# A change to a kernel

A Trainium2 kernel in raw Bass. Each change is traced through the code before it is run; then its result is given, and at the end why.

## The inputs

From the reference program:

~~~python
kernel_name = 'mk_xattn_ffn_d4_seqx_r8_1718f1'
~~~

The reference program's inputs, by name, type and shape:

~~~text
x: float32 [16, 128, 128]
ctx_1024: float32 [16, 128, 128]
L0_xattn_Wq: float32 [128, 128]
L0_xattn_Wkv: float32 [128, 256]
L0_xattn_Wproj: float32 [128, 128]
L0_xattn_q_gamma: float32 [8]
L0_xattn_k_gamma: float32 [8]
L0_ffn_weight: float32 [128, 128]
L0_ffn_ln_gamma: float32 [128]
L0_ffn_ln_beta: float32 [128]
L1_xattn_Wq: float32 [128, 8]
L1_xattn_bq: float32 [8]
L1_xattn_Wout: float32 [128, 128]
L1_xattn_bout: float32 [128]
L1_ffn_cn_w1: float32 [128, 128]
L1_ffn_cn_b1: float32 [128]
L1_ffn_cn_w2: float32 [128, 64]
L1_ffn_cn_b2: float32 [64]
L1_ffn_cn_w3: float32 [64, 32]
L1_ffn_cn_b3: float32 [32]
L1_ffn_cn_w4: float32 [32, 1]
L1_ffn_cn_b4: float32 [1]
L1_ffn_gc_w1: float32 [128, 64]
L1_ffn_gc_b1: float32 [64]
L1_ffn_gc_w2: float32 [64, 32]
L1_ffn_gc_b2: float32 [32]
L1_ffn_gc_w3: float32 [32, 1]
L1_ffn_gc_b3: float32 [1]
L1_ffn_adaptive_range: float32 [1]
L2_xattn_Wq: float32 [128, 128]
L2_xattn_bq: float32 [128]
L2_xattn_Wk: float32 [128, 128]
L2_xattn_bk: float32 [128]
L2_xattn_Wv: float32 [128, 128]
L2_xattn_bv: float32 [128]
L2_xattn_Wo: float32 [128, 128]
L2_xattn_bo: float32 [128]
L2_ffn_w1s: float32 [128, 512]
L2_ffn_w2s: float32 [128, 512]
L2_ffn_w3s: float32 [512, 128]
L2_ffn_W1: float32 [8, 128, 512]
L2_ffn_W2: float32 [8, 128, 512]
L2_ffn_W3: float32 [8, 512, 128]
L2_ffn_Wg: float32 [128, 8]
L3_xattn_Wq: float32 [128, 128]
L3_xattn_bq: float32 [128]
L3_xattn_Wk: float32 [128, 128]
L3_xattn_bk: float32 [128]
L3_xattn_Wv: float32 [128, 128]
L3_xattn_bv: float32 [128]
L3_xattn_Wo: float32 [128, 128]
L3_xattn_bo: float32 [128]
L3_ffn_w1: float32 [512, 128]
L3_ffn_b1: float32 [512]
L3_ffn_w2: float32 [128, 512]
L3_ffn_b2: float32 [128]
~~~

## The kernel

This version passes the check below. Parts that the changes do not touch are left out, as marked.

~~~python
from contextlib import ExitStack
import numpy as np
import concourse.bass as bass
from concourse import mybir
ALU = mybir.AluOpType
ACT = mybir.ActivationFunctionType
AX = mybir.AxisListType
F32 = mybir.dt.float32
BF16 = mybir.dt.bfloat16
I32 = mybir.dt.int32
U32 = mybir.dt.uint32
P = 128
B = 16
H, HD = 16, 8
CB = 4
NC = B // CB
CW = CB * P
# ... lines 18 to 23 left out
FK = FF // P
NX = B + NE - 1
NT = B + NX
T1 = B // 2
# ... lines 28 to 34 stand in the diff
def past(n):
    return n + 1 + LEAD
def past_dma(n, dmas=1):
    return 16 * dmas * (n + 1 + LEAD)
class Chain:
    def __init__(self, eng, sem):
        self.eng, self.sem, self.done = eng, sem, 0
        self.it, self.per, self.at = None, 0, 0
    def step(self, ins):
        ins.then_inc(self.sem, 1)
        self.at += 1
        self.eng.wait_ge(self.sem, self.count())
# ... lines 47 to 57 left out
def make_constants():
    c = {}
    eye = np.eye(P, dtype=np.float32)
    p = np.arange(P)
    c["ident"] = eye
    half, d, place = p // 64, (p % 64) // 8, p % 8
# ... lines 64 to 71 stand in the diff
        for pair in range(2):
            for part in range(2):
                selr[64 * h + 2 * pair + part, pair, :] = 1.0
    c["selr"] = selr.reshape(P, 2 * P)
# ... lines 76 to 80 left out
    for to, fr, s in ((0, 2, 1), (1, 3, -1), (2, 0, -1), (3, 1, 1)):
# ... lines 82 to 84 left out
    c["before"] = (p[:, None] < p[None, :]).astype(np.float32)
    c["first"] = np.broadcast_to(NE - np.arange(NE, dtype=np.float32), (P, NE))
    c["tile_rows"] = np.broadcast_to(P * np.arange(B, dtype=np.float32), (P, B))
    c["tile_no"] = np.broadcast_to(np.arange(NX, dtype=np.float32), (P, NX))
# ... lines 89 to 95 stand in the diff
ST_FFN0, ST_CORR, ST_TWIST, ST_MOE, ST_BIT = 1, 2, 3, 5, 7
K_TOP = int(2 * np.log(256))
# ... lines 98 to 108 left out
def build_program(nc, I, out):
    with ExitStack() as ctx:
        def sb(name, shape, dt=F32):
            return ctx.enter_context(nc.sbuf_tensor(name, shape, dt))
        def sem(name):
            return ctx.enter_context(nc.semaphore(name))
# ... lines 115 to 119 left out
        bank = [t[:, u, :] for t in (score_ps, *prob_ps, chain_ps) for u in range(2)]
        x_sb = sb("x_sb", [P, B, P])
        cst = sb("cst", [P, sum(CWIDTH)])
        C = {}
# ... lines 124 to 127 left out
        ident = C["ident"]
# ... lines 129 to 137 left out
        xT = sb("xT", [P, 2, CW])
        ctx_in = sb("ctx_in", [P, 2, CB, P])
        wraw = sb("wraw", [P, 12, P])
        wq = sb("wq", [P, 3, P])
        wk = sb("wk", [P, 3, P])
        wvo3 = sb("wvo3", [P, 2, P])
        colraw = sb("colraw", [P, 8])
# ... lines 145 to 151 stand in the diff
        negm = sb("negm", [P, 2, 2, 8])
        mpad = sb("mpad", [P, 2, GH, P], BF16)
        maxrows = sb("maxrows", [P, GH * P], BF16)
        selb = sb("selb", [P, 2, P], BF16)
        probs = sb("probs", [P, 2, 2 * GH * P])
# ... lines 157 to 162 stand in the diff
        rs1 = sb("rs1", [P, B])
        lnrow = sb("lnrow", [P, 2, P])
# ... lines 165 to 168 left out
        ones_sq = sb("ones_sq", [P, P])
        mean_sq = sb("mean_sq", [P, P])
        w_c = sb("w_c", [P, HD])
        bq_c = sb("bq_c", [P, HD])
# ... lines 173 to 175 left out
        k1 = sb("k1", [P, P])
# ... lines 177 to 192 left out
        rn = tws
        bvb = mm2
# ... lines 195 to 205 left out
        ctxT = spare_slot(4).rearrange("p (c n) -> p c n", c=NC)
# ... lines 207 to 215 left out
        xs = sb("xs", [P, 2, P])
# ... lines 217 to 237 left out
        qk_dram = [dram(f"qk_parts{l}", [2, NC, 2, 3, P // 2, CW], BF16) for l in range(3)]
        v_dram = [dram(f"v_rows{l}", [NC, P, CB * (H // 2) * VW]) for l in range(3)]
        s_cst, s_cst2 = sem("s_cst"), sem("s_cst2")
        s_x = [sem(f"s_x{c}") for c in range(NC)]
# ... lines 242 to 248 stand in the diff
            s = sem(name)
            s_lead.append((s, per))
# ... lines 251 to 257 stand in the diff
        s_vb = [item(f"s_vb{l}") for l in range(3)]
        s_vst = [item(f"s_vst{u}", 16) for u in range(4)]
        s_stk = [sem(f"s_stk{c}") for c in range(NC)]
        s_stk0 = [sem(f"s_stk_first{c}") for c in range(NC)]
        s_sc, s_max, s_mparts, s_mtp, s_mt = item("s_sc"), item("s_max"), item("s_mparts"), item("s_mtp"), item("s_mt")
        s_xb, s_pad = sem("s_xb"), sem("s_pad")
        s_mhi, s_rden = item("s_mhi"), item("s_rden")
        s_oc, s_or = item("s_oc"), item("s_or")
        s_st, s_exp, s_av, s_norm = item("s_st"), item("s_exp"), item("s_av"), item("s_norm")
        s_atp, s_atc, s_y, s_xup = item("s_atp"), item("s_atc"), item("s_y"), item("s_xup")
        s_done = sem("s_done")
        s_out = sem("s_out")
        s_rp = item("s_rp")
        s_k1p, s_k1 = item("s_k1p"), item("s_k1")
        s_pe1, s_dve1, s_act1 = sem("s_pe1"), sem("s_dve1"), sem("s_act1")
        s_skew = sem("s_skew")
        s_w5e = sem("s_w5e")
        s_w5, s_w7, s_zero = sem("s_w5"), sem("s_w7"), sem("s_zero")
        s_rows, s_scat = sem("s_rows"), sem("s_scat")
        s_gath = [sem(f"s_gath{c}") for c in range(NC)]
# ... lines 278 to 284 left out
        s_bclip = sem("s_bit_clip")
        s_w1 = sem("s_w1")
        s_c1, s_g1, s_c2, s_g2, s_c3, s_g3, s_c4, s_g4, s_cyc, s_twp, s_tws = (
            item(f"s_tw_{k}") for k in ("p1", "g1", "p2", "g2", "p3", "g3", "p4", "g4", "cyc", "twp", "tws"))
        s_dve = sem("s_dve")
        s_sp = sem("s_sp")
        block = ctx.enter_context(nc.Block())
        loads0, loads = [], []
        xcols = xall[:].rearrange("p b t -> p (b t)")
        CN = {1: w_cn[:, 0:P], 2: w_cn[:, P:P + 64], 3: w_cn[0:64, P + 64:P + 96], 4: w_cn[0:32, P + 96:2 * P + 96]}
        GC = {1: w_gc[:, 0:64], 2: w_gc[0:64, 64:96], 3: w_gc[0:32, 96:96 + P]}
        def col(name):
            return I[name].rearrange("(p a) -> p a", a=1)
        def row(name):
            return I[name].rearrange("(a n) -> a n", a=1)
        wsrc = [I["L0_xattn_Wq"], I["L0_xattn_Wkv"][:, 0:P], I["L0_xattn_Wkv"][:, P:2 * P], I["L0_xattn_Wproj"]]
        for l in (1, 2):
# ... lines 302 to 308 stand in the diff
                      (colraw[:, 5 + l:6 + l], col(f"{ATT[l]}_bv")),
                      (borow[:, l, :], row(f"{ATT[l]}_bo").broadcast_to([P, P]))]
        loads += [(w_c[:], I["L1_xattn_Wq"]), (bq_c[:], row("L1_xattn_bq").broadcast_to([P, HD]))]
        loads_mid = [(w_f0[:], I["L0_ffn_weight"]),
              (lnrow[:, 0, :], row("L0_ffn_ln_gamma").broadcast_to([P, P])),
              (lnrow[:, 1, :], row("L0_ffn_ln_beta").broadcast_to([P, P])),
              (wout_c[:], I["L1_xattn_Wout"]), (bout_c[:], row("L1_xattn_bout").broadcast_to([P, P]))]
        loads1 = [(CN[1], I["L1_ffn_cn_w1"]), (CN[2], I["L1_ffn_cn_w2"]), (CN[3], I["L1_ffn_cn_w3"]),
# ... lines 317 to 334 left out
        loads7 = [(wb[:, 0, :].rearrange("p (k d) -> p k d", k=FK), w3rows(I["L3_ffn_w1"])), (wb[:, 1, :], I["L3_ffn_w2"]),
                  (b1row[:], row("L3_ffn_b1").broadcast_to([P, FF])), (b2row[:], row("L3_ffn_b2").broadcast_to([P, P]))]
        def wv(l):
            return wraw[:, 4 * l + 2, :] if l < 2 else wvo3[:, 0, :]
        def wo(l):
            return wraw[:, 4 * l + 3, :] if l < 2 else wvo3[:, 1, :]
        RMS_JOBS = 2 * NC
        K_JOBS = 2 * NC
        def job_late(c, l):
            return RMS_JOBS + 2 * c + l - 1
        def qjob(l, c):
            return RMS_JOBS + K_JOBS + (l - 1) * NC + c
        def vjob(l, c):
            return c if l == 0 else NC + 2 * c + l - 1
        def tjob(st, c):
            return 2 * c + 1 if st == 0 else NC * (1 + st) + c
        def proj(n):
            return bank[4 + n % 2][:]
# ... lines 353 to 377 stand in the diff
            for half in range(2):
                sp.dma_start(dst[half].rearrange("s p n -> p s n"), parts[64 * half:64 * half + 64, u]).then_inc(s_stored[u], 16)
        def of_rms(m):
# ... lines 381 to 405 stand in the diff
            act.activation(ms[:, m % 2, :], ms[:, m % 2, :], ACT.Sqrt, bias=eps6[:, 0:1]).then_inc(s_root, 1)
        def dve_meansq(dve, m):
            dve.wait_ge(s_sq, past(m))
            dve.tensor_reduce(ms[:, m % 2, :], sq[:].rearrange("p (g l d) -> p (g l) d", g=8, d=HD), AX.X, ALU.add).then_inc(s_ms, 1)
        def dve_normed(dve, ch, m):
            inv = ms[:, m % 2, :]
# ... lines 412 to 418 stand in the diff
            pe.wait_ge(s_ctx[c % 2], 16 * (c // 2 + 1))
            pe.wait_ge(s_xT, past(2 * c - 2))
            for k in range(CB):
                mm = pe.transpose(bank[0][:, k * P:(k + 1) * P], ctx_in[:, c % 2, k, :], ident)
            mm.then_inc(s_tr, 1)
        def pe_x_columns(pe, c):
            pe.wait_ge(s_xn, past(c))
            pe.wait_ge(s_xT, past(2 * c - 1))
            for k in range(CB):
                mm = pe.transpose(bank[1][:, k * P:(k + 1) * P], xn[:, c % 2, k, :], ident)
            mm.then_inc(s_tr, 1)
        def act_prep_columns(act, t):
            c = t // 2
            act.wait_ge(s_tr, past(t))
# ... lines 433 to 465 stand in the diff
            sp.dma_start(v_dram[l][c], v_out[:, v % 4].rearrange("p a w -> p (a w)")).then_inc(s_vst[v % 4], 16)
        def values_stored(sp, v):
            sp.wait_ge(s_vst[v % 4], past_dma(v // 4))
        STK_DMAS = 13
        def sp_load(sp, l, c, w, sem=None):
            slot = (q_slot, k_slot)[w][c]
            for half in range(2):
                for turn, s0 in enumerate(((0, 1, 0), (0, 0, 1))[w]):
                    r0 = 64 * half + 16 * turn
                    sp.dma_start(slot[r0:r0 + 16].rearrange("p h b t -> p (h b t)"),
                                 qk_dram[l][w, c, half, s0:s0 + 2].rearrange("s (d h) n -> (s d) (h n)", h=8)
                                 ).then_inc(sem or s_stk[c], 16)
        def sp_load_values(sp, l, c):
            sp.dma_start(v_in[:, c % 2].rearrange("p a w -> p (a w)"), v_dram[l][c]).then_inc(s_stk[c], 16)
# ... lines 480 to 523 left out
        def pe_values(pe, l, b, pair):
            n = B * l + b
            pe.wait_ge(s_exp, past(2 * n + pair))
            if pair == 0:
                pe.wait_ge(s_xup, past(upd(ST_ATT[l], max(b - 2, -1))))
# ... lines 529 to 534 left out
            mm.then_inc(s_av, 1)
        def pe_rows_of_heads(pe, l, b):
            n = B * l + b
            pe.wait_ge(s_oc, past(n))
            for g in range(2):
                mm = pe.transpose(chain_of(n)[:, (2 + g) * P:(3 + g) * P], o_sb[:, n % 2, g * P:(g + 1) * P], ident)
            mm.then_inc(s_or, 1)
        def pe_attT(pe, l, b):
            n = B * l + b
            pe.wait_ge(s_norm, past(n))
            pe.transpose(chain_of(n)[:, 0:P], att[:, n % 2, :], ident).then_inc(s_atp, 1)
        def pe_outproj(pe, l, b):
            n = B * l + b
            pe.wait_ge(s_atc, past(n))
            pe.matmul(chain_of(n)[:, P:2 * P], attT[:, n % 2, :], wo(l), start=True, stop=True).then_inc(s_y, 1)
        def dve_max(dve, l, b, pair):
            n = B * l + b
# ... lines 552 to 559 left out
        def dve_maxlo(dve, l, b):
            n = B * l + b
            dve.wait_ge(s_mhi, past(n))
            dve.tensor_tensor(max_parts(n, 1), negm[:, n % 2].rearrange("p a (f j) -> p a f j", f=2), max_parts(n, 0),
                              ALU.subtract).then_inc(s_mparts, 1)
# ... lines 565 to 568 left out
        def dve_recip(dve, l, b):
            n = B * l + b
            dve.wait_ge(s_or, past(n))
            dve.reciprocal(rden[:].rearrange("p (l f) -> p l f", f=2), heads_ps(n)[:, :, :, HD]).then_inc(s_rden, 1)
# ... lines 573 to 600 left out
        def act_heads(act, l, b):
            n = B * l + b
            act.wait_ge(s_av, past(2 * n + 1))
            act.wait_ge(s_or, past(n - 2))
            act.activation(o_sb[:, n % 2, :], chain_of(n)[:, 0:2 * P], ACT.Copy).then_inc(s_oc, 1)
        def act_attT(act, l, b):
# ... lines 607 to 609 left out
            act.activation(attT[:, n % 2, :], chain_of(n)[:, 0:P], ACT.Copy).then_inc(s_atc, 1)
        def act_maxima(act, l, b):
# ... lines 612 to 614 left out
            act.activation(maxrows[:], prob_ps[0][:, 0, 0:GH * P // 2].bitcast(BF16), ACT.Copy).then_inc(s_mt, 1)
        def act_exp(act, l, b, pair):
            n = B * l + b
            act.wait_ge(s_st, past(2 * (2 * n + pair) + 1))
            act.wait_ge(s_av, past(2 * (n - 1) + pair))
            act.activation(probs[:, pair, :], prob_ps[pair][:].rearrange("p f n -> p (f n)"), ACT.Exp,
                           scale=float(1 / np.sqrt(HD))).then_inc(s_exp, 1)
# ... lines 622 to 649 stand in the diff
                stored(sp, qjob(l, c))
                sp_load(sp, l, c, 0)
        def batches(i):
            return [i + k if 0 <= i + k < B else None for k in (-2, -1, 0, 1)]
# ... lines 654 to 666 stand in the diff
                if one is not None:
# ... lines 668 to 686 left out
        def attention_dve(dve, ch, l):
# ... lines 688 to 695 stand in the diff
                if ahead is not None:
# ... lines 697 to 722 left out
        def attention_sp(sp, l):
            def left(c):
                sp.wait_ge(s_av, past(2 * (B * l + c * CB + CB - 1) + 1))
# ... lines 726 to 738 stand in the diff
            cs = slice(c * CB, (c + 1) * CB)
# ... lines 740 to 746 left out
        def dve_rows(dve, st, c):
            u = c % 2
            rstd_ready(dve, norm(st), c)
            dve.wait_ge(s_tr, past(tjob(st, c - 2) if st == 0 else tjob(st, c) - 2))
# ... lines 751 to 755 left out
        def pe_columns(pe, t, u, src):
            pe.wait_ge(s_xn, past(t - NC))
            pe.wait_ge(s_xT, past(t - 2))
# ... lines 759 to 761 left out
        def act_columns(act, t, u):
            act.wait_ge(s_tr, past(t))
            act.activation(xT[:, u, :], bank[u][:], ACT.Copy).then_inc(s_xT, 1)
# ... lines 765 to 773 left out
        def dve_update_chunk(dve, ch, st, c, rp, scale=None):
# ... lines 775 to 782 left out
            ins.then_inc(s_xup, CB)
            dve.wait_ge(s_xup, past(upd(st, c * CB + CB - 1)))
# ... lines 785 to 787 left out
        def over(row, n):
            return row.unsqueeze(1).broadcast_to([P, n, row.shape[1]])
        def ffn0_dve(dve, ch):
            st = ST_FFN0
            dve.wait_ge(s_wmid, 16 * len(loads_mid))
# ... lines 793 to 798 left out
            for c in range(NC):
# ... lines 800 to 802 left out
                for k in range(CB):
                    b = c * CB + k
                    ins = dve.tensor_scalar(xall[:, b, :], x_sb[:, b, :], mv[:, b, 0:1], rs1[:, b:b + 1],
                                            ALU.subtract, ALU.mult)
                ch.step(ins)
                xc = xall[:, c * CB:(c + 1) * CB, :]
# ... lines 809 to 814 stand in the diff
            beta, gain, lo = sc[:, 3:4], sc[:, 4:5], sc[:, 5:6]
# ... lines 816 to 822 left out
            gam, to_q, to_y = sc[:, 6:7], sc[:, 7:8], sc[:, 8:9]
# ... lines 824 to 828 left out
            dve.drain().then_inc(s_dve1, 1)
            lim = float(np.float32(128.0 - 1e-5))
            def rows(c):
                dve.wait_ge(s_tr, past(tjob(st, c) - 2))
# ... lines 833 to 836 left out
                rows(c)
# ... lines 838 to 843 stand in the diff
            pe.wait_ge(s_dve1, DVE1["amax_col"])
            pe.transpose(bank[6][0:1, 0:P], sc[:, 1:2], ident).then_inc(s_pe1, 1)
# ... lines 846 to 849 left out
            for c in range(NC):
                if c + 1 < NC:
                    pe_columns(pe, tjob(ST_FFN0, c + 1), (c + 1) % 2, xn)
                pe.wait_ge(s_xup, bank_used(ST_FFN0, c))
# ... lines 854 to 858 left out
        def corr_dve(dve, ch):
# ... lines 860 to 871 left out
            ch.step(dve.drain())
# ... lines 873 to 1197 left out
            def step(j, u, turn, up, down, e=None, ahead=False):
                if up is not None:
                    pe_up(pe, j + 1, 1 - u, up, e)
                if turn is not None:
                    pe_tileT(pe, j + 2, u, turn)
                if down is not None:
                    pe_down(pe, j - 1, 1 - u, down)
                e = expert(pe, j + 2) if ahead else None
                pe_gT(pe, j, u)
                return e
# ... lines 1208 to 1347 left out
        def bit_dve(dve, ch):
# ... lines 1349 to 1379 left out
            def bias(c, k):
# ... lines 1381 to 1474 left out
        def bit_act(act):
# ... lines 1476 to 1491 left out
            for c in range(NC + 1):
                if c < NC:
                    act.wait_ge(s_tr, past(tjob(st, c)))
                    act.activation(xqT[:, c % 2, :], bank[c % 2][:, 0:CW // 2].bitcast(BF16), ACT.Copy).then_inc(s_xT, 1)
# ... lines 1496 to 1502 left out
        def bit_pool(pool):
            for c in range(NC):
                q = bq[:, c % 3]
                if c == 0:
                    pool.tensor_tensor(xall[:], x_sb[:], over(b2row[:], B), ALU.add).then_inc(s_xb, 1)
# ... lines 1508 to 1516 left out
        def _(sp):
# ... lines 1518 to 1520 left out
            for t, s in loads0[0::2]:
                sp.dma_start(t, s).then_inc(s_w0, 16)
            context(sp, 1)
# ... lines 1524 to 1531 stand in the diff
                    context(sp, c + 2)
                sp_store(sp, 2 * c, qk_dram[0][1, c])
                sp_values(sp, 0, c)
                sp_store(sp, 2 * c + 1, qk_dram[0][0, c])
# ... lines 1536 to 1558 stand in the diff
            queries_sp(sp, 2)
# ... lines 1560 to 1565 left out
            sp.wait_ge(s_w1, 16 * len(loads1))
            sp.wait_ge(s_w5, 16 * len(loads5))
            sp.wait_ge(s_w5e, 16 * len(loads5e))
            sp.wait_ge(s_w7, 16 * len(loads7))
            sp.wait_ge(s_out, 16 * NC)
        @block.gpsimd
        def _(pool):
# ... lines 1573 to 1578 left out
            pool.memset(v_out.rearrange("p u a (f w) -> p u a f w", f=3)[:, :, :, 0:3:2, HD:HD + 1], 1.0).then_inc(s_early, 1)
            for c in range(NC):
                pool_rstd_chunk(pool, 0, c)
            pool.memset(ones_row[:], 1.0).then_inc(s_const, 1)
            pool.memset(ones_sq[:], 1.0).then_inc(s_const, 1)
# ... lines 1584 to 1590 stand in the diff
                    sp_load(pool, 0, c, w, s_stk0[c])
            after_att = [norm(st) + 1 for st in ST_ATT]
            for n in range(norm(ST_BIT) + 2):
# ... lines 1594 to 1596 left out
                for l in range(3):
                    if n == norm(ST_ATT[l]):
                        if l > 0:
                            pool.wait_ge(s_xn, past(tjob(ST_ATT[l], NC - 1) - NC))
                            pool.wait_ge(s_bor, 1)
                            pool.tensor_tensor(x_sb[:], x_sb[:], over(borow[:, l, :], B), ALU.add).then_inc(s_xb, 1)
                        attention_pool(pool, l)
                        if l == 0:
                            pool.dma_start(rows_dram[T1:T2].rearrange("n t d -> t n d"), over(skew[:], NX)).then_inc(s_zero, 16)
# ... lines 1606 to 1609 left out
        def _(act):
            x_chunk(act, 0)
            for t, s in loads0[1::2]:
                act.dma_start(t, s).then_inc(s_w0, 16)
# ... lines 1614 to 1643 stand in the diff
            queries_act(act, 1)
# ... lines 1645 to 1647 left out
            attention_act(act, 2)
            bit_act(act)
# ... lines 1650 to 1716 stand in the diff
            dve.wait_ge(s_w1, 16 * len(loads1))
# ... lines 1718 to 1725 left out
            dve.drain().then_inc(s_done, 1)
        @block.tensor
# ... lines 1728 to 1769 stand in the diff
            pe.wait_ge(s_w1, 16 * len(loads1))
# ... lines 1771 to 1793 left out
~~~

## The check

Each version is built for the chip and then run in the instruction-level simulator with its race detector on. The run must end, and the outputs must be finite and agree with the reference within bounds. A version can fail by a data race, a semaphore race, a deadlock, NaN or inf, wrong values, a read of memory that it has not written, or a refusal by the build. The simulator fills memory that was never written with NaN and refuses most reads of bytes that still belong to an earlier tile. The race detector takes semaphore waits and drains, with what follows from them, as order. Queue order serves between TensorE's matmuls and transposes, except in the row-tile case below; on another engine it does not order a compute instruction's write after an earlier compute instruction's read, whatever the distance. It also counts as data races, when nothing orders them, two engines on one PSUM bank and 32-partition quadrant, reads included; two matmuls from different row tiles of one tiling mode into one bank and quadrant; and two Pool instructions in which different Q7 cores both read or both write the same 16 partitions, the cores being counted from each operand's start partition. A wait on an engine's compute instruction covers its earlier compute instructions. Most reads of SBUF or PSUM bytes last written under another tensor's name are refused, padding included.

## Change 1, to the kernel above

~~~diff
--- before.py
+++ after.py
@@ -28,7 +28,7 @@
 T2 = T1 + NX
 EPS = 1e-5
 NS = 4
-NP = 3
+NP = 4
 LEAD = 16
 def upd(st, b):
     return B * st + b
@@ -64,8 +64,6 @@
     head = 2 * place + half
     perm = np.zeros((P, P), np.float32)
     perm[head * HD + d, p] = 1.0
-    c["spread_d"] = np.zeros((P, P), np.float32)
-    c["spread_d"][d, p] = 1.0
     c["perm"] = perm
     selr = np.zeros((P, 2, P), np.float32)
     for h in range(2):
@@ -89,7 +87,7 @@
     return c
 CONSTS = make_constants()
 CORDER = list(CONSTS)
-CEARLY = 2
+CEARLY = 1
 CWIDTH = [CONSTS[k].shape[1] for k in CORDER]
 ATT = {0: "L0_xattn", 1: "L2_xattn", 2: "L3_xattn"}
 ST_ATT = (0, 4, 6)
@@ -145,7 +143,6 @@
         colbias = sb("colbias", [P, 8])
         borow = sb("borow", [P, 3, P])
         sq = sb("sq", [P, CW])
-        resid = sb("resid", [P, 2, CW])
         parts = sb("parts", [P, NP, 3, CW], BF16)
         k_own = sb("k_own", [P, 2, 8, CB, P], BF16)
         v_in = sb("v_in", [P, 2, CB * H // 2, VW])
@@ -157,6 +154,9 @@
         o_sb = sq[:].rearrange("p (u n) -> p u n", u=2)
         rden = sb("rden", [P, H])
         ms = sb("ms", [P, 2, CB * H])
+        negid = sb("negid", [P, P], BF16)
+        gam = sb("gam", [P, 2, HD])
+        wkg = sb("wkg", [P, P])
         att = sb("att", [P, 2, P])
         attT = sb("attT", [P, 2, P])
         xall = sb("xall", [P, B, P])
@@ -242,7 +242,7 @@
         s_w0, s_w, s_wmid = sem("s_w0"), sem("s_w"), sem("s_wmid")
         s_ctx = [sem("s_ctx_even"), sem("s_ctx_odd")]
         s_early, s_const = sem("s_early"), sem("s_const")
-        s_wt0, s_wprep0 = sem("s_wt0"), sem("s_wprep0")
+        s_wprep0 = sem("s_wprep0")
         s_wt, s_wprep = sem("s_wt"), sem("s_wprep")
         s_lead = []
         def item(name, per=1):
@@ -251,7 +251,7 @@
             return s
         s_var, s_rstd = item("s_var"), item("s_rstd")
         s_xn, s_tr, s_xT = item("s_xn"), item("s_tr"), item("s_xT")
-        s_proj, s_hi, s_r1, s_mid, s_lo = item("s_proj"), item("s_hi"), item("s_r1"), item("s_mid"), item("s_lo")
+        s_proj, s_hi, s_r1, s_mid, s_r2, s_lo = (item(f"s_{k}") for k in ("proj", "hi", "r1", "mid", "r2", "lo"))
         s_rr, s_sq, s_ms, s_root, s_rms = item("s_rr"), item("s_sq"), item("s_ms"), item("s_root"), item("s_rms")
         s_stored = [item(f"s_stored{k}", 32) for k in range(NP)]
         s_vp, s_bor, s_borp = item("s_vp"), sem("s_bor"), sem("s_borp")
@@ -302,7 +302,7 @@
             wsrc += [I[f"{ATT[l]}_{w}"] for w in ("Wq", "Wk", "Wv", "Wo")]
         for i, s in enumerate(wsrc):
             (loads0 if i < 3 else loads).append((wraw[:, i, :], s))
-        loads0 += [(colraw[0:HD, 0:1], col("L0_xattn_q_gamma")), (colraw[0:HD, 1:2], col("L0_xattn_k_gamma"))]
+        loads0 += [(gam[:, k, :], row(f"L0_xattn_{w}_gamma").broadcast_to([P, HD])) for k, w in enumerate("qk")]
         for l in (1, 2):
             loads += [(colraw[:, 2 * l:2 * l + 1], col(f"{ATT[l]}_bq")),
                       (colraw[:, 2 * l + 1:2 * l + 2], col(f"{ATT[l]}_bk")),
@@ -353,25 +353,27 @@
         def stored(eng, n):
             eng.wait_ge(s_stored[n % NP], past_dma(n // NP, 2))
         def pe_project(pe, n, w, xs):
-            pe.wait_ge(s_r1, past(n - 2))
+            pe.wait_ge(s_lo, past(n - 2))
             pe.matmul(proj(n), w, xs, start=True, stop=True).then_inc(s_proj, 1)
-        def act_hi(act, n, bias=0.0, scale=1.0):
+        def pe_less_hi(pe, n):
+            pe.wait_ge(s_hi, past(n))
+            pe.matmul(proj(n), negid[:], parts[:, n % NP, 1, :], start=False, stop=True, skip_group_check=True).then_inc(s_r1, 1)
+        def pe_less_mid(pe, n):
+            pe.wait_ge(s_mid, past(n))
+            pe.matmul(proj(n), negid[:], parts[:, n % NP, 0, :], start=False, stop=True, skip_group_check=True).then_inc(s_r2, 1)
+        def act_hi(act, n, bias=0.0):
             act.wait_ge(s_proj, past(n))
             stored(act, n - NP)
-            act.activation(parts[:, n % NP, 1, :], proj(n), ACT.Identity, bias=bias, scale=scale).then_inc(s_hi, 1)
-        def act_mid(act, n):
+            act.activation(parts[:, n % NP, 1, :], proj(n), ACT.Identity, bias=bias).then_inc(s_hi, 1)
+        def act_mid(act, n, bias=0.0):
             act.wait_ge(s_r1, past(n))
-            act.activation(parts[:, n % NP, 0, :], resid[:, n % 2, :], ACT.Identity).then_inc(s_mid, 1)
-        def dve_r1(dve, n, op, scalar):
-            r, hi = resid[:, n % 2, :], parts[:, n % NP, 1, :]
-            dve.wait_ge(s_lo, past(n - 2))
-            dve.wait_ge(s_hi, past(n))
-            dve.scalar_tensor_tensor(out=r, in0=proj(n), scalar=scalar, in1=hi,
-                                     op0=op, op1=ALU.subtract).then_inc(s_r1, 1)
-        def dve_lo(dve, n):
-            dve.wait_ge(s_mid, past(n))
-            dve.tensor_tensor(parts[:, n % NP, 2, :], resid[:, n % 2, :], parts[:, n % NP, 0, :],
-                              ALU.subtract).then_inc(s_lo, 1)
+            act.activation(parts[:, n % NP, 0, :], proj(n), ACT.Identity, bias=bias).then_inc(s_mid, 1)
+        def dve_mid(dve, n, bias=0.0):
+            dve.wait_ge(s_r1, past(n))
+            dve.tensor_scalar(parts[:, n % NP, 0, :], proj(n), bias, None, ALU.add).then_inc(s_mid, 1)
+        def act_lo(act, n, bias=0.0):
+            act.wait_ge(s_r2, past(n))
+            act.activation(parts[:, n % NP, 2, :], proj(n), ACT.Identity, bias=bias).then_inc(s_lo, 1)
         def sp_store(sp, n, dst):
             u = n % NP
             sp.wait_ge(s_lo, past(n))
@@ -381,25 +383,31 @@
             return m // 2, m % 2 == 0
         def grouped(t):
             return t.rearrange("p (g d l) -> p g d l", g=8, d=HD)
+        def square_ps(m):
+            return bank[6 if m % 2 == 0 else 3]
+        def normed_ps(m):
+            return bank[2 + m % 2]
         def pe_rms_rows(pe, m):
             c, is_k = of_rms(m)
             xs = ctxT[:, c, :] if is_k else xT[:, c % 2, :]
             pe.wait_ge(s_xT, past(m))
+            pe.wait_ge(s_sq, past(m - 2))
             pe.wait_ge(s_rms, past(m - 2))
-            for k in range(CB):
-                mm = pe.matmul(bank[2 + m % 2][:, k * P:(k + 1) * P], xs[:, k * P:(k + 1) * P],
-                               (wk if is_k else wq)[:, 0, :], start=True, stop=True)
+            for ps, w in ((square_ps(m), wk[:, 0, :]), (normed_ps(m), wkg[:])) if is_k else ((normed_ps(m), wq[:, 0, :]),):
+                for k in range(CB):
+                    mm = pe.matmul(ps[:, k * P:(k + 1) * P], xs[:, k * P:(k + 1) * P], w, start=True, stop=True)
             mm.then_inc(s_rr, 1)
         def pe_rms_columns(pe, m):
             pe.wait_ge(s_rms, past(m))
-            pe.wait_ge(s_r1, past(m - 2))
+            pe.wait_ge(s_lo, past(m - 2))
             for k in range(CB):
-                mm = pe.transpose(proj(m)[:, k * P:(k + 1) * P], rn[:, m % 2, k * P:(k + 1) * P], ident)
+                mm = pe.matmul(proj(m)[:, k * P:(k + 1) * P], rn[:, m % 2, k * P:(k + 1) * P], ident,
+                               start=k == 0, stop=k == CB - 1)
             mm.then_inc(s_proj, 1)
         def act_square(act, m):
             act.wait_ge(s_rr, past(m))
             act.wait_ge(s_ms, past(m - 1))
-            act.activation(sq[:].rearrange("p (g l d) -> p g d l", g=8, d=HD), grouped(bank[2 + m % 2][:]), ACT.Square,
+            act.activation(sq[:].rearrange("p (g l d) -> p g d l", g=8, d=HD), grouped(square_ps(m)[:]), ACT.Square,
                            scale=float(1 / np.sqrt(HD))).then_inc(s_sq, 1)
         def act_root(act, m):
             act.wait_ge(s_ms, past(m))
@@ -412,7 +420,7 @@
             dve.wait_ge(s_root, past(m))
             ch.step(dve.reciprocal(inv, inv))
             dve.wait_ge(s_proj, past(m - 2))
-            dve.tensor_tensor(grouped(rn[:, m % 2, :]), grouped(bank[2 + m % 2][:]),
+            dve.tensor_tensor(grouped(rn[:, m % 2, :]), grouped(normed_ps(m)[:]),
                               inv.rearrange("p (g l) -> p g l", g=8).unsqueeze(2).broadcast_to([P, 8, HD, 8]),
                               ALU.mult).then_inc(s_rms, 1)
         def pe_ctx_columns(pe, c):
@@ -433,33 +441,25 @@
             if t % 2 == 1:
                 act.wait_ge(s_rr, past(t - 4))
             act.activation(ctxT[:, c, :] if t % 2 == 0 else xT[:, c % 2, :], bank[t % 2][:], ACT.Copy).then_inc(s_xT, 1)
+        def value_ps(l):
+            return bank[6 if l == 1 else 7]
         def pe_values_rows(pe, l, c):
-            v = vjob(l, c)
-            if l == 0:
-                pe.wait_ge(s_vb[0], past(c - 2))
-            elif c > 0:
-                pe.wait_ge(s_vb[l], past(c - 1))
+            pe.wait_ge(s_vb[l], past(c - 1))
             for k in range(CB):
-                mm = pe.matmul(bank[6 + v % 2][:, k * P:(k + 1) * P], ctxT[:, c, k * P:(k + 1) * P], wv(l),
+                mm = pe.matmul(value_ps(l)[:, k * P:(k + 1) * P], ctxT[:, c, k * P:(k + 1) * P], wv(l),
                                start=True, stop=True)
             mm.then_inc(s_vp, 1)
-        def value_slots(v):
+        def value_slots(l, v):
             o = v_out[:, v % 4].rearrange("p a (h w) -> p a h w", h=3)[:, :, 0:3:2, 0:HD]
-            return o, bank[6 + v % 2][:].rearrange("p (a h d) -> p a h d", h=2, d=HD)
+            return o, value_ps(l)[:].rearrange("p (a h d) -> p a h d", h=2, d=HD)
         def value_slot_free(eng, v):
             eng.wait_ge(s_vst[v % 4], past_dma(v // 4 - 1))
         def act_values(act, l, c):
             v = vjob(l, c)
             act.wait_ge(s_vp, past(v))
             value_slot_free(act, v)
-            o, i = value_slots(v)
+            o, i = value_slots(l, v)
             act.activation(o, i, ACT.Copy).then_inc(s_vb[l], 1)
-        def dve_values(dve, l, c):
-            v = vjob(l, c)
-            dve.wait_ge(s_vp, past(v))
-            value_slot_free(dve, v)
-            o, i = value_slots(v)
-            dve.tensor_copy(o, i).then_inc(s_vb[l], 1)
         def sp_values(sp, l, c):
             v = vjob(l, c)
             sp.wait_ge(s_vb[l], past(c))
@@ -622,28 +622,101 @@
         def queries_pe(pe, l):
             pe_columns(pe, tjob(ST_ATT[l], 0), 0, xn)
             for c in range(NC):
+                pe.wait_ge(s_xT, past(tjob(ST_ATT[l], c)))
+                pe_project(pe, qjob(l, c), wq[:, l, :], xT[:, c % 2, :])
+                pe_less_hi(pe, qjob(l, c))
                 if c + 1 < NC:
                     pe_columns(pe, tjob(ST_ATT[l], c + 1), (c + 1) % 2, xn)
-                pe.wait_ge(s_xT, past(tjob(ST_ATT[l], c)))
-                pe_project(pe, qjob(l, c), wq[:, l, :], xT[:, c % 2, :])
+                pe_less_mid(pe, qjob(l, c))
         def queries_act(act, l):
             bias = colbias[:, 2 * l:2 * l + 1]
             act_columns(act, tjob(ST_ATT[l], 0), 0)
             for c in range(NC):
+                act_hi(act, qjob(l, c), bias)
                 if c + 1 < NC:
-                    if c > 0:
-                        act.wait_ge(s_proj, past(qjob(l, c - 1)))
                     act_columns(act, tjob(ST_ATT[l], c + 1), (c + 1) % 2)
-                act_hi(act, qjob(l, c), bias=bias)
-                act_mid(act, qjob(l, c))
+                act_lo(act, qjob(l, c), bias)
         def queries_dve(dve, l):
             bias = colbias[:, 2 * l:2 * l + 1]
             dve_rows(dve, ST_ATT[l], 0)
             for c in range(NC):
                 if c + 1 < NC:
                     dve_rows(dve, ST_ATT[l], c + 1)
-                dve_r1(dve, qjob(l, c), ALU.add, bias)
-                dve_lo(dve, qjob(l, c))
+                dve_mid(dve, qjob(l, c), bias)
+        def permuted(t):
+            return t.rearrange("p (l f d) -> p f d l", f=2, d=HD)
+        def by_half(t):
+            return t.rearrange("p (f d l) -> p f d l", f=2, d=HD)
+        def late_pe(pe):
+            pe.wait_ge(s_w, 16 * len(loads))
+            pe.wait_ge(s_xup, past(upd(ST_ATT[0], B - 1)))
+            for k in range(4):
+                pe.transpose(bank[6][:, k * P:(k + 1) * P], wraw[:, 8 + k, :], ident)
+            pe.matmul(bank[7][:, 2:6], C["perm"], colraw[:, 2:6], start=True, stop=True).then_inc(s_wt, 1)
+            for b in range(B):
+                mm = pe.matmul(bank[3][:, b * HD:(b + 1) * HD], ctxT[:, b // CB, (b % CB) * P:(b % CB + 1) * P], w_c[:],
+                               start=True, stop=True)
+            mm.then_inc(s_k1p, 1)
+            pe.wait_ge(s_wprep, 1)
+            for l in (1, 2):
+                mm = pe.matmul(bank[2][:, (l - 1) * P:l * P], bvb[:, l - 1, :], wo(l), start=True, stop=True)
+            mm.then_inc(s_borp, 1)
+            for j in range(K_JOBS + 1):
+                n, c, l = RMS_JOBS + j, j // 2, 1 + j % 2
+                if j < K_JOBS:
+                    pe_project(pe, n, wk[:, l, :], ctxT[:, c, :])
+                if j > 0:
+                    pe_less_mid(pe, n - 1)
+                if j < K_JOBS:
+                    pe_values_rows(pe, l, c)
+                    pe_less_hi(pe, n)
+            pe.wait_ge(s_lo, past(RMS_JOBS + K_JOBS - 1))
+            for l in (1, 2):
+                pe.wait_ge(s_vb[l], past(NC - 1))
+            pe.wait_ge(s_k1, past(0))
+            pe.wait_ge(s_bor, 1)
+        def late_act(act):
+            act.wait_ge(s_w, 16 * len(loads))
+            act.wait_ge(s_const, 6)
+            for w, k in ((wq, 0), (wk, 1)):
+                act.activation(by_half(w[:, 1, :]), permuted(wraw[:, 4 + k, :]), ACT.Copy)
+            for l in (1, 2):
+                act.activation(bvb[:, l - 1, :], ones_sq[:], ACT.Copy, scale=colraw[:, 5 + l:6 + l])
+            act.wait_ge(s_wt, 1)
+            for w, k in ((wq, 0), (wk, 1)):
+                act.activation(by_half(w[:, 2, :]), permuted(bank[6][:, k * P:(k + 1) * P]), ACT.Copy)
+            act.activation(wvo3[:].rearrange("p k n -> p (k n)"), bank[6][:, 2 * P:4 * P], ACT.Copy)
+            act.activation(colbias[:, 2:6], bank[7][:, 2:6], ACT.Copy)
+            act.drain().then_inc(s_wprep, 1)
+            act.wait_ge(s_wprep, 1)
+            def kb(j):
+                l = 1 + j % 2
+                return colbias[:, 2 * l + 1:2 * l + 2]
+            for j in range(K_JOBS + 1):
+                n = RMS_JOBS + j
+                if j < K_JOBS:
+                    act_hi(act, n, kb(j))
+                if j > 0:
+                    act_lo(act, n - 1, kb(j - 1))
+                if j < K_JOBS:
+                    act_values(act, 1 + j % 2, j // 2)
+                    act_mid(act, n, kb(j))
+        def late_dve(dve):
+            dve.wait_ge(s_borp, 1)
+            dve.tensor_tensor(borow[:, 1:3, :], borow[:, 1:3, :],
+                              bank[2][:, 0:2 * P].rearrange("p (k n) -> p k n", k=2), ALU.add).then_inc(s_bor, 1)
+            dve.wait_ge(s_k1p, past(0))
+            dve.tensor_tensor(k1[:].rearrange("p (b d) -> p b d", d=HD), bank[3][:, 0:P].rearrange("p (b d) -> p b d", d=HD),
+                              over(bq_c[:], B), ALU.add).then_inc(s_k1, 1)
+        def late_sp(sp):
+            for c in range(NC):
+                for l in (1, 2):
+                    sp_store(sp, job_late(c, l), qk_dram[l][1, c])
+                    sp_values(sp, l, c)
+            for n in range(RMS_JOBS + K_JOBS - NP, RMS_JOBS + K_JOBS):
+                stored(sp, n)
+            for v in range(2 * NC, 3 * NC):
+                values_stored(sp, v)
         def queries_sp(sp, l):
             for c in range(NC):
                 sp_store(sp, qjob(l, c), qk_dram[l][0, c])
@@ -654,13 +727,12 @@
         def attention_pe(pe, l):
             if l == 0:
                 pe.wait_ge(s_xT, past(2 * NC - 1))
-                pe.wait_ge(s_k1, past(NC - 1))
-                pe.wait_ge(s_r1, past(RMS_JOBS + K_JOBS - 1))
-                for k in (1, 2):
-                    pe.wait_ge(s_vb[k], past(NC - 1))
+                pe.wait_ge(s_rms, past(RMS_JOBS - 1))
+                pe.wait_ge(s_lo, past(RMS_JOBS - 1))
+                pe.wait_ge(s_vb[0], past(NC - 1))
             else:
                 pe.wait_ge(s_xT, past(tjob(ST_ATT[l], NC - 1)))
-                pe.wait_ge(s_r1, past(qjob(l, NC - 1)))
+                pe.wait_ge(s_lo, past(qjob(l, NC - 1)))
             pe.wait_ge(s_pad, l + 1)
             for i in range(-1, B + 2):
                 two, one, this, ahead = batches(i)
@@ -688,8 +760,7 @@
             if l > 0:
                 dve.wait_ge(s_xb, l)
             else:
-                for k in (1, 2):
-                    dve.wait_ge(s_vb[k], past(NC - 1))
+                dve.wait_ge(s_vb[0], past(NC - 1))
             dve.memset(chain_ps[:, :, 0:2 * P], 0.0).then_inc(s_pad, 1)
             for i in range(-1, B + 2):
                 two, one, this, ahead = batches(i)
@@ -726,13 +797,13 @@
             for c in range(2):
                 left(c)
                 sp_load_values(sp, l, c + 2)
-            if l + 1 < 3:
-                for c in range(NC):
-                    left(c)
-                    if c < 2 or l + 1 < 2:
-                        sp_load(sp, l + 1, c, 1)
-                    if c >= 2:
-                        sp_load_values(sp, l + 1, c - 2)
+        def next_keys_sp(sp, l):
+            for c in range(NC):
+                sp.wait_ge(s_av, past(2 * (B * l + c * CB + CB - 1) + 1))
+                if c < 2 or l + 1 < 2:
+                    sp_load(sp, l + 1, c, 1)
+                if c >= 2:
+                    sp_load_values(sp, l + 1, c - 2)
         def rstd_ready(eng, n, c):
             eng.wait_ge(s_rstd, past(NC * n + c))
         def pool_rstd_chunk(pool, n, c):
@@ -809,6 +880,7 @@
                 ch.step(dve.tensor_tensor(xc, xc, over(lnrow[:, 0, :], CB), ALU.mult))
                 ch.step(dve.tensor_tensor(xc, xc, over(lnrow[:, 1, :], CB), ALU.add))
                 ch.step(dve.tensor_reduce(amax[:, c:c + 1], flat(xc), AX.X, ALU.max, apply_absolute_value=True))
+            late_dve(dve)
             dve.tensor_reduce(sc[:, 1:2], amax[:], AX.X, ALU.max).then_inc(s_dve1, 1)
             dve.wait_ge(s_pe1, PE1["amaxT"])
             dve.tensor_reduce(sc[0:1, 2:3], bank[6][0:1, 0:P], AX.X, ALU.max).then_inc(s_dve1, 1)
@@ -838,6 +910,7 @@
             for c in range(NC):
                 dve_update_chunk(dve, ch, st, c, c, scale=to_y)
         def ffn0_pe(pe):
+            late_pe(pe)
             pe.wait_ge(s_wmid, 16 * len(loads_mid))
             pe.wait_ge(s_dve1, DVE1["wabs0"])
             pe.matmul(bank[5][:, 0:1], ones_sq[:], sc[:, 0:1], start=True, stop=True).then_inc(s_pe1, 1)
@@ -1524,8 +1597,6 @@
             for c in range(1, NC):
                 x_chunk(sp, c)
             sp.dma_start(cst[:, early:], I["consts"][:, early:]).then_inc(s_cst2, 16)
-            for t, s in loads:
-                sp.dma_start(t, s).then_inc(s_w, 16)
             for c in range(NC):
                 if c + 2 < NC:
                     sp.wait_ge(s_tr, past(2 * c))
@@ -1536,23 +1607,18 @@
                 if 1 <= c < 3:
                     values_stored(sp, c - 1)
                     sp_load_values(sp, 0, c - 1)
-            for c in range(NC):
-                for l in (1, 2):
-                    sp_store(sp, job_late(c, l), qk_dram[l][1, c])
-                    sp_values(sp, l, c)
-            for group, s_group in ((loads_mid, s_wmid), (loads1, s_w1), (loads7, s_w7)):
+            for group, s_group in ((loads, s_w), (loads_mid, s_wmid), (loads1, s_w1), (loads7, s_w7)):
                 for t, s in group:
                     sp.dma_start(t, s).then_inc(s_group, 16)
-            for n in range(RMS_JOBS + K_JOBS - NP, RMS_JOBS + K_JOBS):
-                stored(sp, n)
-            for v in range(2 * NC, 3 * NC):
-                values_stored(sp, v)
             attention_sp(sp, 0)
+            late_sp(sp)
+            next_keys_sp(sp, 0)
             corr_sp(sp)
             queries_sp(sp, 1)
             for t, s in loads5:
                 sp.dma_start(t, s).then_inc(s_w5, 16)
             attention_sp(sp, 1)
+            next_keys_sp(sp, 1)
             for t, s in loads5e:
                 sp.dma_start(t, s).then_inc(s_w5e, 16)
             moe_sp(sp)
@@ -1584,7 +1650,8 @@
             pool.memset(mean_sq[:], 1.0 / (B * HD)).then_inc(s_const, 1)
             pool.memset(mpad[:], 0.0).then_inc(s_const, 1)
             pool.memset(skew[:], 0.0).then_inc(s_const, 1)
-            pool.wait_ge(s_const, 5)
+            pool.memset(colraw[:, 0:2], 0.0).then_inc(s_const, 1)
+            pool.wait_ge(s_const, 6)
             for c in range(NC):
                 for w in (1, 0):
                     stored(pool, 2 * c + 1 - w)
@@ -1614,30 +1681,20 @@
             act.wait_ge(s_early, 4)
             act_prep_columns(act, 0)
             act.wait_ge(s_wprep0, 1)
-            for i in range(RMS_JOBS + 1):
+            for i in range(RMS_JOBS + 2):
                 if i < RMS_JOBS:
                     act_square(act, i)
-                if i > 0:
-                    act_hi(act, i - 1, scale=colbias[:, i % 2:i % 2 + 1])
-                if i < RMS_JOBS:
                     act_root(act, i)
                 if i + 1 < RMS_JOBS:
                     act_prep_columns(act, i + 1)
-                if i > 0:
-                    act_mid(act, i - 1)
+                if i > 1:
+                    act_lo(act, i - 2)
+                if 0 < i <= RMS_JOBS:
+                    act_hi(act, i - 1)
                 if i < RMS_JOBS and i % 2 == 0:
                     act_values(act, 0, i // 2)
-            act.wait_ge(s_wprep, 1)
-            for j in range(K_JOBS + 1):
-                n = RMS_JOBS + j
-                if j < K_JOBS:
-                    l = 1 + j % 2
-                    act_hi(act, n, bias=colbias[:, 2 * l + 1:2 * l + 2])
-                    if l == 1:
-                        act_values(act, 1, j // 2)
-                if j > 0:
-                    act_mid(act, n - 1)
             attention_act(act, 0)
+            late_act(act)
             columns_act(act, ST_FFN0)
             corr_act(act)
             twist_act(act)
@@ -1650,67 +1707,36 @@
         @block.vector
         def _(dve):
             ch = Chain(dve, s_dve)
-            def permuted(t):
-                return t.rearrange("p (l f d) -> p f d l", f=2, d=HD)
-            def by_half(t):
-                return t.rearrange("p (f d l) -> p f d l", f=2, d=HD)
             dve.wait_ge(s_cst, 16)
             dve.tensor_copy(identb[:], ident)
+            dve.tensor_scalar(negid[:], ident, -1.0, None, ALU.mult)
             dve.wait_ge(s_w0, 16 * len(loads0))
             for w, k in ((wq, 0), (wk, 1)):
                 dve.tensor_copy(by_half(w[:, 0, :]), permuted(wraw[:, k, :]))
-            dve.wait_ge(s_wt0, 1)
-            dve.tensor_copy(colbias[:, 0:2], bank[7][:, 0:2]).then_inc(s_wprep0, 1)
+            ch.step(dve.tensor_tensor(gam[:, 0, :], gam[:, 0, :], gam[:, 1, :], ALU.mult))
+            dve.tensor_tensor(by_half(wkg[:]), by_half(wk[:, 0, :]),
+                              gam[:, 0, :].unsqueeze(1).unsqueeze(3).broadcast_to([P, 2, HD, 8]), ALU.mult).then_inc(s_wprep0, 1)
             dve.wait_ge(s_early, 2)
             for c in range(2):
                 dve.wait_ge(s_x[c], 16)
                 dve_stats_of(dve, ch, range(c * CB, (c + 1) * CB))
             dve_rows(dve, 0, 0)
-            for i in range(RMS_JOBS + 1):
+            for i in range(RMS_JOBS + 2):
                 c = i // 2
                 if i < RMS_JOBS:
                     dve_meansq(dve, i)
-                if i > 0:
-                    dve_r1(dve, i - 1, ALU.mult, colbias[:, i % 2:i % 2 + 1])
+                if i > 1:
+                    dve_mid(dve, i - 2)
                 if i < RMS_JOBS:
                     dve_normed(dve, ch, i)
-                if i > 0:
-                    dve_lo(dve, i - 1)
                 if i % 2 == 0 and c + 2 < NC:
                     dve.wait_ge(s_x[c + 2], 16)
                     dve_stats_of(dve, ch, range((c + 2) * CB, (c + 3) * CB))
                 if i % 2 == 1 and c + 1 < NC:
                     dve_rows(dve, 0, c + 1)
-            dve.wait_ge(s_w, 16 * len(loads))
-            dve.wait_ge(s_const, 5)
-            for w, k in ((wq, 0), (wk, 1)):
-                dve.tensor_copy(by_half(w[:, 1, :]), permuted(wraw[:, 4 + k, :]))
-            for l in (1, 2):
-                dve.tensor_scalar(bvb[:, l - 1, :], ones_sq[:], colraw[:, 5 + l:6 + l], None, ALU.mult)
-            dve.wait_ge(s_wt, 1)
-            for w, k in ((wq, 0), (wk, 1)):
-                dve.tensor_copy(by_half(w[:, 2, :]), permuted(bank[6][:, k * P:(k + 1) * P]))
-            dve.tensor_copy(wvo3[:].rearrange("p k n -> p (k n)"), bank[6][:, 2 * P:4 * P])
-            dve.tensor_copy(colbias[:, 2:6], bank[7][:, 2:6])
+            dve.wait_ge(s_const, 6)
             dve.wait_ge(s_cst2, 16)
-            dve.tensor_copy(selb[:].rearrange("p a n -> p (a n)"), C["selr"])
-            dve.drain().then_inc(s_wprep, 1)
-            for j in range(K_JOBS + 1):
-                n, c, l = RMS_JOBS + j, j // 2, 1 + j % 2
-                if j < K_JOBS:
-                    if j == 0:
-                        dve.wait_ge(s_borp, 1)
-                        dve.tensor_tensor(borow[:, 1:3, :], borow[:, 1:3, :],
-                                          bank[2][:, 0:2 * P].rearrange("p (k n) -> p k n", k=2), ALU.add).then_inc(s_bor, 1)
-                    dve_r1(dve, n, ALU.add, colbias[:, 2 * l + 1:2 * l + 2])
-                    if l == 2:
-                        dve_values(dve, 2, c)
-                        dve.wait_ge(s_k1p, past(c))
-                        dve.tensor_tensor(k1[:, c * (CB * HD):(c + 1) * (CB * HD)].rearrange("p (b d) -> p b d", d=HD),
-                                          bank[2 + c % 2][:, 0:CB * HD].rearrange("p (b d) -> p b d", d=HD),
-                                          over(bq_c[:], CB), ALU.add).then_inc(s_k1, 1)
-                if j > 0:
-                    dve_lo(dve, n - 1)
+            ch.step(dve.tensor_copy(selb[:].rearrange("p a n -> p (a n)"), C["selr"]))
             attention_dve(dve, ch, 0)
             ffn0_dve(dve, ch)
             corr_dve(dve, ch)
@@ -1728,42 +1754,23 @@
         def _(pe):
             pe.wait_ge(s_cst, 16)
             pe_ctx_columns(pe, 0)
-            pe.wait_ge(s_w0, 16 * len(loads0))
-            pe.matmul(bank[7][:, 0:2], C["spread_d"][0:HD, :], colraw[0:HD, 0:2], start=True, stop=True).then_inc(s_wt0, 1)
             pe.wait_ge(s_wprep0, 1)
-            for i in range(RMS_JOBS + 1):
+            for i in range(RMS_JOBS + 2):
                 if i < RMS_JOBS:
                     pe_rms_rows(pe, i)
-                    if i % 2 == 0:
-                        pe_values_rows(pe, 0, i // 2)
+                if i > 1:
+                    pe_less_hi(pe, i - 2)
+                if i < RMS_JOBS and i % 2 == 0:
+                    pe_values_rows(pe, 0, i // 2)
                 if i + 1 < RMS_JOBS:
                     if i % 2 == 0:
                         pe_x_columns(pe, (i + 1) // 2)
                     else:
                         pe_ctx_columns(pe, (i + 1) // 2)
-                if i > 0:
+                if 0 < i <= RMS_JOBS:
                     pe_rms_columns(pe, i - 1)
-            pe.wait_ge(s_w, 16 * len(loads))
-            pe.wait_ge(s_vb[0], past(NC - 1))
-            for k in range(4):
-                pe.transpose(bank[6][:, k * P:(k + 1) * P], wraw[:, 8 + k, :], ident)
-            pe.matmul(bank[7][:, 2:6], C["perm"], colraw[:, 2:6], start=True, stop=True).then_inc(s_wt, 1)
-            pe.wait_ge(s_wprep, 1)
-            pe.wait_ge(s_rms, past(RMS_JOBS - 1))
-            for l in (1, 2):
-                mm = pe.matmul(bank[2][:, (l - 1) * P:l * P], bvb[:, l - 1, :], wo(l), start=True, stop=True)
-            mm.then_inc(s_borp, 1)
-            for j in range(K_JOBS):
-                c, l = j // 2, 1 + j % 2
-                pe_project(pe, RMS_JOBS + j, wk[:, l, :], ctxT[:, c, :])
-                pe_values_rows(pe, l, c)
-                if l == 2:
-                    pe.wait_ge(s_bor, 1)
-                    pe.wait_ge(s_k1, past(c - 2))
-                    for k in range(CB):
-                        mm = pe.matmul(bank[2 + c % 2][:, k * HD:(k + 1) * HD], ctxT[:, c, k * P:(k + 1) * P], w_c[:],
-                                       start=True, stop=True)
-                    mm.then_inc(s_k1p, 1)
+                if i > 1:
+                    pe_less_mid(pe, i - 2)
             attention_pe(pe, 0)
             ffn0_pe(pe)
             corr_pe(pe)
~~~

### Trace

1. Hunks in order.
- `NP` 3→4: `parts` slots and `s_stored` count.
- `spread_d` dropped, `CEARLY` 2→1: only `ident` loads early.
- `resid` removed; `negid`, `gam`, `wkg` added.
- `s_wt0` removed, `s_r2` added.
- Gammas now load as broadcast rows into `gam`, not `colraw`.
- The three-part split now subtracts hi and mid in PSUM (banks 4, 5) by `negid` matmuls; mid moves to VectorE, lo to ScalarE.
- RMS: even jobs use bank 6 for squares and bank 2 for values, odd jobs use bank 3.
- Values: layer 0 in bank 7, layer 1 in bank 6, layer 2 in bank 7.
- Late keys, values, weight preparation and `k1` move after attention 0 (`late_pe`, `late_act`, `late_dve`, `late_sp`).
- Attention start waits change; `next_keys_sp` is split off.
- `loads` is issued by SP after the layer-0 stores, no longer before them.
- Pool gains a memset of `colraw[:, 0:2]`; `s_const` waits go to 6.
- The RMS loops run one trip more.

2. Space per partition. `parts` grows by 3·512·2 = 3072 B, `negid` by 256, `gam` by 64, `wkg` by 512: 3904 B. Removed are `resid` 4096 B and 512 B of constants. The total shrinks by 704 B.

3. Does the PSUM subtraction accumulate as meant? `pe_project` writes 512 columns with `start=True`, so all bits are set and `negid` with `start=False` adds. `pe_rms_columns` uses `start=k == 0`: k=0 clears the bank's bits, and k=1..3 find theirs clear and overwrite. This is the rule in the Trainium skill's PSUM page, so after four blocks all 512 bits are set. Each bias is applied at read: hi = p+b, then p−hi+b, then p−hi−mid+b. The arithmetic holds.

4. Bank order in the split. hi reads after `s_proj`; `pe_less_hi` waits `s_hi`; mid reads after `s_r1`; `pe_less_mid` waits `s_mid`; lo reads after `s_r2`; job n+2 waits `s_lo` of n. No two engines overlap on bank 4 or 5.

5. RMS loop by hand.
- i=0: rows(0), values(0), x columns(0); ACT square(0), root(0), prep(1); DVE meansq(0), normed(0).
- i=1: rows(1), ctx columns(1), rms columns(0) after `s_rms`(0); ACT ends with hi(0).
- i=2: rows(2) waits sq(0) and rms(0); less_hi(0) needs hi(0), done in ACT trip 1; columns(1); less_mid(0) needs DVE mid(0), which follows meansq(2) and r1(0). ACT lo(0) then needs r2(0), posted at PE's trip end.
- i=5: hi(4) waits stored(0), whose lo came in trip 2.
- i=9: less_hi(7), mid(7), less_mid(7), lo(7) end the chain.
No cycle. Bank 6 and bank 3 squares are released by `s_sq` of m−2, bank 2 and bank 3 values by `s_rms` of m−2.

6. `wkg`: `gam` is multiplied under `ch.step`, whose wait covers the earlier `wk` copies, and `s_wprep0` is posted by the `wkg` write. PE waits `s_wprep0` before its first rows. `negid` precedes both on the same engine. The local `gam` in `ffn0_dve` is that function's own name. Closed.

7. Attention 0 start. Banks 0, 1 are released by `s_xT`, 2 and 3 by `s_rms`(7), 4 and 5 by `s_lo`(7), 7 by `s_vb[0]`. DVE's memset of `chain_ps` waits `s_vb[0]` and has already waited `s_sq`. `selb` is written under `ch.step` before the `s_pad` increment that PE waits for. Constants after `ident` are reached by DVE's `s_cst2` wait.

8. The removed waits on `s_w`. Before, PE and DVE both ran `wait_ge(s_w, 16 * len(loads))` ahead of attention 0. Both are gone from there; the printed waits left are in `late_pe` and `late_act`, each after attention 0 in its engine's program. Which operands of attention 0 come through `loads`? `wsrc` begins Wq, Wkv half, Wkv half, Wproj, and the line is `(loads0 if i < 3 else loads).append((wraw[:, i, :], s))`. So index 3, `L0_xattn_Wproj` into `wraw[:, 3, :]`, is in `loads`.

9. Who reads it? `wo(0)` is `wraw[:, 4 * 0 + 3, :]`, and `pe_outproj` issues `pe.matmul(chain_of(n)[:, P:2 * P], attT[:, n % 2, :], wo(l), ...)` after `pe.wait_ge(s_atc, past(n))` only. `s_atc` comes from ACT's copy of a PE transpose, itself behind `s_norm` from attention. With l=0, b=0 this runs inside `attention_pe(pe, 0)`, before `late_pe`.

10. Could another path carry the load's completion? `loads` is issued on SP after the last layer-0 store and then `attention_sp(sp, 0)` follows. Attention waits for `s_stk` and `s_stk0` DMAs. The Trainium skill's DMA page states that two DMAs on one queue are not ordered by it; the order that it gives a kernel author is the completion semaphore at its full count. The increments of Wproj go to `s_w`. ACT has no `s_w` wait before `attention_act(act, 0)`, DVE none now, and Pool shows none in its printed lines. The changed start waits of `attention_pe` do not name it. Lines 529 to 534 and 668 to 686 among others are left out; the old program had no need of `s_w` there, and the printed code shows none. The DMA write of `wraw[:, 3, :]` and the matmul's read are unordered.

11. The late stage, briefly. `late_pe` waits `s_w` and the last `s_xup`, so banks 2, 3, 6, 7 are free. Its loop alternates project(j), less_mid(j−1), values, less_hi(j) against ACT hi(j), lo(j−1), values, mid(j): j=0 passes, j=1 needs mid(0), posted in trip 0; j=4 needs stored(8) from `late_sp`, which SP reaches after `attention_sp`. No cycle. `borow`, `bq_c` and `bank[2]` reach DVE through `s_borp`, `s_k1p`. `colraw[:, 0:2]` by Pool is disjoint from the DMA columns 2 to 7.

12. Weighing. The split, banks and loops close. The unclosed place is the layer-0 output projection: its weight is loaded in the group whose wait was moved behind attention 0, and the load itself was moved later. The order is missing on every schedule, so the race detector should name it; if the load lands late in simulation, never-written bytes would be a second form of the same fault. The forecast is a data race on `wraw`.

Verdict before the run: it fails with a data race (chance of passing: 8 in 100).

### Result

The version failed with a data race.

~~~text
RaceCondition: Single-core race (core 0)
READ(wraw) without proper synchronization with prior op WRITE(wraw) that updates s_w to 16, but this READ only waited on s_w >= 0. The prior op is SDMA packets on HWDGE queue of SP (qSPDynamicHW) engines 0,1,2,3,4,5,6,7,8,9,10,11,12,13,14,15 (#34 on engine 0).
Prior Instruction I-102 :  SP DMACopy out=[dt.float32@wraw_set+384:[[1536, 128], [1, 128]]] in=[dt.float32@in_L0_xattn_Wproj_set:[[128, 128], [1, 128]]] queue=qSPDynamicHW mode=Copy oob_is_err=True cce_op=AluOpType.bypass single_packet=False ant_dge_precooked=True  update:S[s_w]+=16
Current Instruction I-5028 :  PE Matmult wait:S[s_atc]>=17 out=[dt.float32@chain_ps_set+128:[[1024, 128], [1, 128]]] in=[dt.float32@wraw_set+384:[[1536, 128], [1, 128]], dt.float32@attT_set:[[256, 128], [1, 128]]] start_tensor_calc=True stop_tensor_calc=True tile_size=(128, 128) tile_position=(0, 0)  update:S[s_y]++1
~~~

## Trying a fix

Steps 8 to 10 found this: I-102 writes `L0_xattn_Wproj` to `wraw` at offset 384 and adds 16 to `s_w`; I-5028, the `pe_outproj` matmul, waits only for `s_atc` >= 17, its item count for n=0. TensorE needs the full `s_w` count before attention 0.

~~~diff
--- before.py
+++ after.py
@@ -727,4 +727,5 @@
         def attention_pe(pe, l):
             if l == 0:
+                pe.wait_ge(s_w, 16 * len(loads))
                 pe.wait_ge(s_xT, past(2 * NC - 1))
                 pe.wait_ge(s_rms, past(RMS_JOBS - 1))
~~~

The wait takes the full count of all `loads`, so `wraw[:, 3, :]` has landed before any `wo(0)` matmul. SP issues `loads` after the layer-0 stores and before `attention_sp(sp, 0)`, and those stores need nothing of attention 0, so no cycle arises. No space changes. The remaining risk is a hidden second fault: `loads_mid`, `loads1` and `loads7` are now issued before the late stage, and some of their destinations are in left-out lines. A pass is more likely than not. Chance of passing: 70 in 100.

The patched version passed the check.

The run confirms that the full `s_w` count ahead of attention 0 cures the race; the patched version was not run on a chip. "TensorE needs the full `s_w` count before attention 0" is too strong: only the first `pe_outproj` needs it. The patch therefore also holds back attention 0's earlier TensorE work until the whole group has landed. The same wait at the head of `pe_outproj` for `n == 0` would order less.

## Why change 1 failed

The deciding rule, from the Trainium skill's DMA page, is that only the full completion count shows that a DMA's data has landed. The loads of this group share `s_w`, so that is the whole group's count. Before the change, TensorE and VectorE waited for it ahead of attention 0; the change left TensorE's wait only in `late_pe`, behind the reads of `wo(0)`.

A chip is exposed too: by that page a slow load leaves the matmul reading old bytes of `wraw`. Not run on a chip.

The trace in hindsight. The forecast of the trace was right, and steps 8 to 10 decided it.

Step 1 is too broad in "mid moves to VectorE": `late_act` runs `act_mid(act, n, kb(j))`, so the late keys' mid stays on ScalarE; the RMS and query jobs use `dve_mid`. Step 11's order does use ScalarE for it.

Step 10 leaned on left-out lines for the absence of another `s_w` wait; the message settles that for the matmul's read. The patched version adds one wait and passes, so the split, banks and loops closed in steps 3 to 7 and 11 hold in the simulator.

To carry over. When a block that holds a DMA group's wait moves behind another stage, list every tensor loaded in that group and check that each reader now ahead of the wait is still ordered after a count that proves its tensor landed, by its own wait or by one that it follows. Where the loads share one semaphore and are in flight together, the count to wait for on that semaphore is the group's full count.
